# A change to a kernel

A Trainium2 kernel in raw Bass. Each change is traced through the code before it is run; then its result is given, and at the end why.

## The inputs

From the reference program:

~~~python
kernel_name = 'mk_prb_d1_jaxref_r8_3da866'
~~~

The reference program's inputs, by name, type and shape:

~~~text
L0_attn_x: float32 [16, 256, 128]
L0_attn_in_proj_w: float32 [4, 384, 128]
L0_attn_in_proj_b: float32 [4, 384]
L0_attn_out_proj_w: float32 [4, 128, 128]
L0_attn_out_proj_b: float32 [4, 128]
L0_attn_ffn1_w: float32 [4, 512, 128]
L0_attn_ffn1_b: float32 [4, 512]
L0_attn_ffn2_w: float32 [4, 128, 512]
L0_attn_ffn2_b: float32 [4, 128]
L0_attn_ln1_w: float32 [4, 128]
L0_attn_ln1_b: float32 [4, 128]
L0_attn_ln2_w: float32 [4, 128]
L0_attn_ln2_b: float32 [4, 128]
L0_attn_final_w: float32 [128]
L0_attn_final_b: float32 [128]
L0_ffn_router_prob: float32 [4, 256, 4]
L0_ffn_norm_w: float32 [128]
L0_ffn_norm_b: float32 [128]
L0_ffn_q_w: float32 [128, 128]
L0_ffn_q_b: float32 [128]
L0_ffn_k_w: float32 [128, 128]
L0_ffn_k_b: float32 [128]
L0_ffn_v_w: float32 [128, 128]
L0_ffn_v_b: float32 [128]
L0_ffn_o_w: float32 [128, 128]
L0_ffn_o_b: float32 [128]
~~~

## The kernel

This version passes the check below. Parts that the changes do not touch are left out, as marked.

~~~python
from contextlib import ExitStack
import numpy as np
import concourse.bass as bass
from concourse import mybir
F32 = mybir.dt.float32
F32R = mybir.dt.float32r
BF16 = mybir.dt.bfloat16
ALU = mybir.AluOpType
ACT = mybir.ActivationFunctionType
AX = mybir.AxisListType
P = 128
BATCH, T, D = 16, 256, 128
NT = T // P
LAYERS, FF = 4, 512
NF = FF // P
EPS = 1e-5
GROUPS = 4
# ... lines 18 to 20 left out
MAX_ROW = 127
MASKED = -1e30
A_Q, A_K, A_V, A_BV, A_BQ, A_BK, A_LNW, A_LNB, A_COLS = 0, 128, 256, 384, 512, 513, 514, 515, 516
C_O, C_BO, C_W1, C_W2, C_B2, C_LNW, C_LNB, C_B1, C_COLS = 0, 128, 256, 768, 1280, 1408, 1409, 1410, 1414
CF_COLS = 256
class Plan:
    def __init__(self, name, heads, causal, feed_forward, rounds):
        self.name, self.heads, self.causal, self.feed_forward, self.rounds = name, heads, causal, feed_forward, rounds
        self.dh = D // heads
        self.hg = heads // GROUPS
        self.scale = float(np.float32((self.dh if causal else D) ** -0.5))
        self.max_chunks = NT * self.hg // 2
# ... lines 33 to 89 stand in the diff
    eng.wait_ge(sem, value)
# ... lines 91 to 105 stand in the diff
            return ctx.enter_context(nc.sbuf_tensor(name, shape, dt))
        def ps(name, shape):
            return ctx.enter_context(nc.psum_tensor(name, shape, F32))
        def sem(name):
            return ctx.enter_context(nc.semaphore(name))
        state = sb("state", [P, BATCH, NT, D])
        rest = sb("rest", [P, BATCH, NT, D])
        wa = {"F": sb("wa_f", [P, A_COLS]), "L": sb("wa_l", [P, A_COLS])}
        wc = {"F": sb("wc_f", [P, CF_COLS]), "L": sb("wc_l", [P, C_COLS])}
# ... lines 115 to 117 left out
        qbd = {"L": sb("qbd_l", [P, 2, ENCODER.heads, T], F32R), "F": sb("qbd_f", [P, 2, EXPERT.heads, T], F32R)}
        kst = {"L": sb("kst_l", [P, 2, GROUPS, T], F32R), "F": sb("kst_f", [P, 2, GROUPS, T], F32R)}
        probs = sb("probs", [P, GROUPS, 3, 512])
        vst = {"L": sb("vst_l", [P, 2, NT, 2, 8, 32]), "F": sb("vst_f", [P, 2, NT, 1, 8, 32])}
# ... lines 122 to 133 left out
        hi = sb("hi", [P, 2, 2 * T], F32R)
        lo = sb("lo", [P, 2, 2 * T], F32R)
        negm = sb("negm", [P, 2, NT, 16])
        negt = sb("negt", [16, 2, NT, P], F32R)
        ost = sb("ost", [P, 2, 2, T])
# ... lines 139 to 147 left out
        identb = sb("identb", [P, P], BF16)
        maskf = sb("maskf", [P, 2, P])
        maskb = sb("maskb", [P, 2, P], BF16)
        masktf = sb("masktf", [P, 4, P])
        masktb = sb("masktb", [P, 4, P], BF16)
# ... lines 153 to 160 stand in the diff
        s_initv = sem("s_initv")
        s_rows = sem("s_rows")
        s_stats = sem("s_stats")
        s_mv = sem("s_mv")
        s_eps = sem("s_eps")
        s_rstd = sem("s_rstd")
        s_norm = sem("s_norm")
# ... lines 168 to 174 stand in the diff
        block = ctx.enter_context(nc.Block())
        @block.sync
        def _(sp):
# ... lines 178 to 183 left out
            for dst, src in ((wa["F"], wa_f), (wc["F"], wc_f), (fin, fin_w), (seg_rows, seg_in), (seg_cols, seg_out)):
                sp.dma_start(dst[:], src).then_inc(s_w, 16)
            sp.wait_ge(s_initv, 3)
            sp.dma_start(rq, rows_q[:, 2048:4096]).then_inc(s_rows, 16)
            def keep_parts(q, dmas, u, r, s):
                sc = split[s]
# ... lines 190 to 201 stand in the diff
                qd = qbd[plan.name][:, s].bitcast(F32).rearrange("p (g i) t -> p g i t", g=GROUPS)
                kd = kst[plan.name][:, s].bitcast(F32)
                for rep in range(3):
                    ks = sc[PARTS[1][rep]].rearrange("(g r) c t -> c r g t", g=GROUPS)[1]
                    sp.dma_start(kd[CH * rep:CH * rep + CH, :, :], ks).then_inc(q.stk[s], 16)
                    qs = sc[PARTS[0][rep]].rearrange("(g i d) c t -> c i d g t", g=GROUPS, i=plan.hg)[0]
# ... lines 208 to 267 stand in the diff
                    sp.wait_ge(s_final, 2 * m + s + 1)
                    sp.dma_start(ov[2 * m + s], fo[:, s, :, :]).then_inc(s_store[s], 16)
            for s in range(2):
                sp.wait_ge(s_store[s], 16 * BATCH // 2)
        @block.gpsimd
        def _(pool):
# ... lines 274 to 287 left out
            pool.tensor_copy(masktb[:], masktf[:]).then_inc(s_init, 1)
# ... lines 289 to 293 left out
            def inverse_deviation(q, stage, u, s):
# ... lines 295 to 297 left out
                settle(pool, passed_pool)
# ... lines 299 to 322 stand in the diff
                                last = pool.tensor_tensor(xb[:, s, t, :], state[:, bt, t, :], wc["L"][:, C_BO:C_BO + D], ALU.add)
                            last.then_inc(q.c_xb, 1)
                        else:
                            pool.wait_ge(s_norm, u + 1)
                            wait_past(pool, q.c_done, u - 1)
                            settle(pool, passed_pool)
                            pool.tensor_tensor(xb[:, s, :, :], state[:, u, :, :], rest[:, u, :, :], ALU.add)\
                                .then_inc(q.c_xb, 1)
                    elif step == "op" and plan.feed_forward:
                        inverse_deviation(q, "C", u, s)
                        wait_past(pool, q.c_done, BATCH + u - 1)
                        settle(pool, passed_pool)
                        for t in range(NT):
                            last = pool.tensor_tensor(xb2[:, s, t, :], state[:, u % BATCH, t, :], wc["L"][:, C_B2:C_B2 + D], ALU.add)
# ... lines 337 to 345 stand in the diff
            init = [0]
# ... lines 347 to 379 left out
                initial(dve.tensor_copy(kst["L"][ALIBI_ROW:P, s, :, :].rearrange("p g t -> p (g t)"), rk))
                initial(dve.tensor_copy(kst["F"][ALIBI_ROW:P, s, :, :].rearrange("p g t -> p (g t)"), rkf))
# ... lines 382 to 389 left out
            dve.wait_ge(s_w, 16 * 5)
# ... lines 391 to 396 stand in the diff
                dve.wait_ge(done, u + 1)
                settle(dve, passed_dve)
# ... lines 399 to 410 left out
            def split_queries_and_keys(plan, q, u, r, s):
                w = wa[plan.name]
                dve.wait_ge(q.a_qk, u + 1)
                wait_past(dve, q.a_lo, u - 1)
                dve.tensor_scalar(y[:, s, 0:T], dense[0][:, 0:T], w[:, A_BQ:A_BQ + 1], plan.scale, ALU.add, ALU.mult)\
                   .then_inc(q.a_y, 1)
# ... lines 417 to 424 stand in the diff
                wait_past(dve, q.b_pv, GROUPS * (u - 1))
                bias = wa[plan.name][:, A_BV:A_BV + D]
                halves = 2 if plan.causal else 1
                for h in range(halves):
                    width = D // halves
                    for t in range(NT):
                        i0 = dense[1][:, t * D + h * width:t * D + (h + 1) * width].rearrange("p (h d) -> p h d", d=plan.dh)
                        i1 = bias[:, h * width:(h + 1) * width].rearrange("p (h d) -> p h d", d=plan.dh)
# ... lines 433 to 452 stand in the diff
                dve.wait_ge(q.c_ot, u + 1)
                dve.reciprocal(rec[:, s, 0:slots], v[:, :, plan.dh]).then_inc(q.c_rec, 1)
                dve.wait_ge(q.c_rec, u + 1)
                wait_past(dve, q.c_at, u - 1)
# ... lines 457 to 469 stand in the diff
                            dve.wait_ge(q.c_done, u + 1)
# ... lines 471 to 478 stand in the diff
                        split_queries_and_keys(plan, q, u, r, s)
# ... lines 480 to 494 stand in the diff
                        if plan.feed_forward:
# ... lines 496 to 508 stand in the diff
                            dve.tensor_tensor(rest[:, bt, :, :], tmp[:, s, :, :], xb[:, s, :, :], ALU.add).then_inc(q.c_done, 1)
                    elif step == "xt2":
                        normalise(q, "C", u, s, state[:, bt])
                    elif step == "f2":
                        dve.wait_ge(q.c_f2, u + 1)
# ... lines 514 to 525 stand in the diff
            weight = fin[:, 0, :].unsqueeze(1).to_broadcast([P, NT, D])
            bias = fin[:, 1, :].unsqueeze(1).to_broadcast([P, NT, D])
            def finish(m, s):
# ... lines 529 to 534 left out
                dve.wait_ge(s_norm, BATCH + 3 * b + 1)
                dve.tensor_tensor(tmp[:, s, :, :], tmp[:, s, :, :], weight, ALU.mult).then_inc(s_norm, 1)
                dve.tensor_tensor(rest[:, b, :, :], rest[:, b, :, :], bias, ALU.add).then_inc(s_norm, 1)
                dve.wait_ge(s_norm, BATCH + 3 * b + 3)
# ... lines 539 to 544 left out
                    finish(m, s)
# ... lines 546 to 599 stand in the diff
                            if f % 2 == 0:
# ... lines 601 to 612 stand in the diff
                for k, src in enumerate(sources):
# ... lines 614 to 698 stand in the diff
                            for i in range(plan.hg):
                                if plan.causal:
                                    col, lead = i, half_ == 0 and kt == 0
                                    q0 = P * kt
                                    src = (probs[:, g[0], i // 2, (i % 2) * T:(i % 2 + 1) * T] if kt == 0 else
# ... lines 704 to 706 left out
                                else:
                                    col, lead, q0 = 2 * half_ + i, kt == 0, 0
# ... lines 709 to 743 stand in the diff
                                                 start=True, stop=True)
# ... lines 745 to 751 stand in the diff
                                                 wc["L"][:, C_W2 + f * D:C_W2 + (f + 1) * D], start=(f == 0),
# ... lines 753 to 770 stand in the diff
            pe.wait_ge(s_w, 16 * 5)
            run(EXPERT)
            pe.wait_ge(S["F"].c_done, BATCH)
# ... lines 774 to 797 left out
def kernel(**inputs):
# ... lines 799 to 806 left out
    wa, wc = [], []
# ... lines 808 to 829 left out
    for name, a in named.items():
        a = np.ascontiguousarray(a)
        arrays[f"in_{name}"] = a
        args.append(nc.dram_tensor(f"in_{name}", a.shape, mybir.dt.from_np(a.dtype), kind="ExternalInput").ap())
# ... lines 834 to 837 left out
~~~

## The check

Each version is built for the chip and then run in the instruction-level simulator with its race detector on. The run must end, and the outputs must be finite and agree with the reference within bounds. A version can fail by a data race, a semaphore race, a deadlock, NaN or inf, wrong values, a read of memory that it has not written, or a refusal by the build. The simulator fills memory that was never written with NaN and refuses most reads of bytes that still belong to an earlier tile.

## Change 1, to the kernel above

~~~diff
--- before.py
+++ after.py
@@ -33,57 +33,83 @@
         self.exp_chunks = 3 if causal else 2
         self.slot = 16 if causal else 32
         self.stack_dmas = 3 * self.hg + 3
-        self.a_jobs = {"xt": 1, "qk": 0, "v": 1}
-        self.c_jobs = {"ot": 0, "at": 1, "op": 0}
-        if feed_forward:
-            self.c_jobs.update({"xt2": 1, "f1a": 0, "f1b": 1, "f2": 0})
-    def steps(self, a=True, b=True, c=True):
-        late = [("ot", "C", 0), ("ot", "C", 1), ("at", "C", 0), ("at", "C", 1), ("op", "C", 0), ("op", "C", 1)]
+        self.units = 2 * rounds
+    def slot_steps(self, s):
+        out = [("negt", s)]
         if self.feed_forward:
-            late += [("xt2", "C", 0), ("f1", "C", 0), ("xt2", "C", 1), ("f1", "C", 1), ("f2", "C", 0), ("f2", "C", 1)]
-        if not c:
-            late = []
-        out = []
-        if b:
-            maxes = [("max", "B", s, g) for s in range(2) for g in range(GROUPS)]
-            per = -(-len(late) // 7) if late else 0
-            for k, m in enumerate(maxes):
-                out.append(m)
-                if k == 4:
-                    out.append(("negt", "B", 0))
-                out += late[:per]
-                late = late[per:]
-        out += late
-        ahead = [("ln", "A", 0), ("ln", "A", 1), ("xt", "A", 0), ("qk", "A", 0), ("xt", "A", 1), ("qk", "A", 1)]
-        behind = [[("v", "A", s), ("stack", "A", s)] for s in range(2)]
-        if not a:
-            ahead, behind = [], [[], []]
-        if not b:
-            return out + ahead + behind[0] + behind[1]
-        out += ahead[:4] + [("negt", "B", 1)] + ahead[4:]
-        order = [(s, g) for s in range(2) for g in range(GROUPS)]
-        for k, (s, g) in enumerate(order):
-            out.append(("exp", "B", s, g))
-            if k:
-                out.append(("pv", "B", *order[k - 1]))
-            if k == GROUPS:
-                out += behind[0]
-        return out + [("pv", "B", *order[-1])] + behind[1]
+            out += [("f1", s - 2), ("f2", s - 2)]
+        out.append(("ln", s + 2))
+        between = [[("ot", s - 1)], [("at", s - 1), ("xt", s + 2)], [("op", s - 1), ("qk", s + 2)],
+                   [("xt2", s - 1)] if self.feed_forward else []]
+        for g in range(GROUPS):
+            for ch in range(max(self.exp_chunks, self.max_chunks)):
+                if ch < self.exp_chunks:
+                    out.append(("exp", s, g, ch))
+                if ch < self.max_chunks:
+                    out.append(("max", s + 1, g, ch))
+            if g:
+                out.append(("pv", s, g - 1))
+            out += between[g]
+        return out + [("pv", s, GROUPS - 1), ("v", s + 2), ("stack", s + 2)]
+    def steps(self, n):
+        for step, off, *g in self.slot_steps(0) + self.slot_steps(1):
+            u = 2 * n + off
+            if not isinstance(n, int) or 0 <= u < self.units:
+                yield step, u, off % 2, n + off // 2, g, off
 EXPERT = Plan("F", 8, False, False, BATCH // 2)
 ENCODER = Plan("L", 16, True, True, LAYERS * BATCH // 2)
-class Sems:
-    NAMES = (
-        "a_stats a_mv a_eps a_rstd a_xn a_xt a_xnt a_mask a_qk a_v a_y a_hi a_lo a_vst "
-        "b_max b_red b_nt b_negt b_s b_exp b_pv "
-        "c_ost c_ot c_rec c_attn c_at c_attnt c_op c_xb c_add c_add2 c_stats c_mv c_eps c_rstd c_xn2 c_xt2 c_xn2t "
-        "c_f1 c_gelu c_f2 c_xb2 c_done wa wc wa_ok wc_ok bank0 bank1"
-    ).split()
-    BY_SLOT = "scr stk nmax".split()
-    def __init__(self, nc, ctx, plan):
-        for name in self.NAMES:
-            self.__dict__[name] = ctx.enter_context(nc.semaphore(f"{plan.name}_{name}"))
-        for name in self.BY_SLOT:
-            self.__dict__[name] = [ctx.enter_context(nc.semaphore(f"{plan.name}_{name}{s}")) for s in range(2)]
+class Semaphores:
+    def __init__(self, sem, name):
+        self.a_stats = sem(f"{name}_a_stats")
+        self.a_mv = sem(f"{name}_a_mv")
+        self.a_eps = sem(f"{name}_a_eps")
+        self.a_rstd = sem(f"{name}_a_rstd")
+        self.a_xn = sem(f"{name}_a_xn")
+        self.a_xt = sem(f"{name}_a_xt")
+        self.a_xnt = sem(f"{name}_a_xnt")
+        self.a_mask = sem(f"{name}_a_mask")
+        self.a_qk = sem(f"{name}_a_qk")
+        self.a_v = sem(f"{name}_a_v")
+        self.a_y = sem(f"{name}_a_y")
+        self.a_hi = sem(f"{name}_a_hi")
+        self.a_lo = sem(f"{name}_a_lo")
+        self.a_vst = sem(f"{name}_a_vst")
+        self.b_max = sem(f"{name}_b_max")
+        self.b_red = sem(f"{name}_b_red")
+        self.b_nt = sem(f"{name}_b_nt")
+        self.b_negt = sem(f"{name}_b_negt")
+        self.b_s = sem(f"{name}_b_s")
+        self.b_exp = sem(f"{name}_b_exp")
+        self.b_pv = sem(f"{name}_b_pv")
+        self.c_ost = sem(f"{name}_c_ost")
+        self.c_ot = sem(f"{name}_c_ot")
+        self.c_rec = sem(f"{name}_c_rec")
+        self.c_attn = sem(f"{name}_c_attn")
+        self.c_at = sem(f"{name}_c_at")
+        self.c_attnt = sem(f"{name}_c_attnt")
+        self.c_op = sem(f"{name}_c_op")
+        self.c_xb = sem(f"{name}_c_xb")
+        self.c_add = sem(f"{name}_c_add")
+        self.c_add2 = sem(f"{name}_c_add2")
+        self.c_stats = sem(f"{name}_c_stats")
+        self.c_mv = sem(f"{name}_c_mv")
+        self.c_eps = sem(f"{name}_c_eps")
+        self.c_rstd = sem(f"{name}_c_rstd")
+        self.c_xn2 = sem(f"{name}_c_xn2")
+        self.c_xt2 = sem(f"{name}_c_xt2")
+        self.c_xn2t = sem(f"{name}_c_xn2t")
+        self.c_f1 = sem(f"{name}_c_f1")
+        self.c_gelu = sem(f"{name}_c_gelu")
+        self.c_f2 = sem(f"{name}_c_f2")
+        self.c_xb2 = sem(f"{name}_c_xb2")
+        self.c_done = sem(f"{name}_c_done")
+        self.wa = sem(f"{name}_wa")
+        self.wc = sem(f"{name}_wc")
+        self.wa_ok = sem(f"{name}_wa_ok")
+        self.wc_ok = sem(f"{name}_wc_ok")
+        self.parts = [sem(f"{name}_parts{s}") for s in range(2)]
+        self.stk = [sem(f"{name}_stk{s}") for s in range(2)]
+        self.nmax = [sem(f"{name}_nmax{s}") for s in range(2)]
 def wait_past(eng, sem, value):
     if isinstance(value, int) and value <= 0:
         return
@@ -91,15 +117,13 @@
 def settle(eng, passed):
     eng.sem_inc(passed, 1)
 def rounds_of(eng, plan, body):
-    body(-1, True, False, False)
-    body(0, True, True, False)
-    body(1, True, True, True)
+    body(-1)
+    body(0)
+    body(1)
     with eng.Fori(2, plan.rounds - 1) as n:
-        body(n, True, True, True)
-    body(plan.rounds - 1, False, True, True)
-    body(plan.rounds, False, False, True)
-def round_of(stage, n):
-    return n + {"A": 1, "B": 0, "C": -1}[stage]
+        body(n)
+    body(plan.rounds - 1)
+    body(plan.rounds)
 def build(nc, x_in, wa_l, wc_l, wa_f, wc_f, fin_w, rows_q, rows_k, rows_kf, seg_in, seg_out, out):
     with ExitStack() as ctx:
         def sb(name, shape, dt=F32):
@@ -153,8 +177,8 @@
         split = nc.dram_tensor("split", [2, 2, P, 2, T], F32, kind="Internal").ap()
         dense = [ps("dense0", [P, 512]), ps("dense1", [P, 512])]
         mxp = ps("mxp", [P, 2, 512])
-        exp_ps = ps("exp_ps", [P, 2, 512])
-        pvp = ps("pvp", [P, 2, 512])
+        exp_ps = ps("exp_ps", [P, 3, 512])
+        pvp = ps("pvp", [P, 512])
         s_x = sem("s_x")
         s_w = sem("s_w")
         s_init = sem("s_init")
@@ -168,7 +192,7 @@
         s_final = sem("s_final")
         s_store = [sem(f"s_store{s}") for s in range(2)]
         passed_dve, passed_pool, passed_sp = sem("passed_dve"), sem("passed_pool"), sem("passed_sp")
-        S = {p.name: Sems(nc, ctx, p) for p in (EXPERT, ENCODER)}
+        S = {p.name: Semaphores(sem, p.name) for p in (EXPERT, ENCODER)}
         rq = hid[0:32, :, :, :].rearrange("p a b c -> p (a b c)")
         rk = y[0:32, :, :].rearrange("p a b -> p (a b)")
         rkf = ost[0:32, :, :, :].rearrange("p a b c -> p (a b c)")
@@ -190,12 +214,12 @@
                 wait_past(sp, q.stk[s], 16 * dmas * r)
                 settle(sp, passed_sp)
                 sp.wait_ge(q.a_hi, u + 1)
-                sp.dma_start(sc[0].rearrange("p c t -> p (c t)"), hi[:, s, :].bitcast(F32)).then_inc(q.scr[s], 16)
+                sp.dma_start(sc[0].rearrange("p c t -> p (c t)"), hi[:, s, :].bitcast(F32)).then_inc(q.parts[s], 16)
                 sp.wait_ge(q.a_lo, u + 1)
-                sp.dma_start(sc[1].rearrange("p c t -> p (c t)"), lo[:, s, :].bitcast(F32)).then_inc(q.scr[s], 16)
+                sp.dma_start(sc[1].rearrange("p c t -> p (c t)"), lo[:, s, :].bitcast(F32)).then_inc(q.parts[s], 16)
             def stack_queries_and_keys(plan, q, u, r, s):
                 sc = split[s]
-                sp.wait_ge(q.scr[s], 32 * (r + 1))
+                sp.wait_ge(q.parts[s], 32 * (r + 1))
                 settle(sp, passed_sp)
                 wait_past(sp, q.b_s, plan.exp_chunks * GROUPS * (u - 1))
                 settle(sp, passed_sp)
@@ -208,60 +232,62 @@
                     for i in range(plan.hg):
                         r0 = CH * rep + plan.dh * i
                         sp.dma_start(qd[r0:r0 + plan.dh, :, i, :], qs[i]).then_inc(q.stk[s], 16)
-            def steps(plan, n, a, b, c):
-                q = S[plan.name]
-                for step, stage, s, *_ in plan.steps(a, b, c):
-                    r = round_of(stage, n)
-                    u = 2 * r + s
-                    if step == "qk":
-                        keep_parts(q, plan.stack_dmas, u, r, s)
-                    elif step == "stack":
-                        stack_queries_and_keys(plan, q, u, r, s)
-                    elif step == "negt":
-                        sp.wait_ge(q.b_negt, u + 1)
-                        sp.dma_start(qbd[plan.name][MAX_ROW:MAX_ROW + 1, s, :, :].bitcast(F32),
-                                     negt[0:plan.heads, s, :, :].bitcast(F32)).then_inc(q.nmax[s], 16)
-            rounds_of(sp, EXPERT, lambda n, a, b, c: steps(EXPERT, n, a, b, c))
+            def share(plan, q, step, u, s, r):
+                if step == "qk":
+                    keep_parts(q, plan.stack_dmas, u, r, s)
+                elif step == "stack":
+                    stack_queries_and_keys(plan, q, u, r, s)
+                elif step == "negt":
+                    sp.wait_ge(q.b_negt, u + 1)
+                    sp.dma_start(qbd[plan.name][MAX_ROW:MAX_ROW + 1, s, :, :].bitcast(F32),
+                                 negt[0:plan.heads, s, :, :].bitcast(F32)).then_inc(q.nmax[s], 16)
+            def expert_round(n):
+                for step, u, s, r, *_ in EXPERT.steps(n):
+                    share(EXPERT, S["F"], step, u, s, r)
+            rounds_of(sp, EXPERT, expert_round)
             q, per = S["L"], BATCH // 2
             sp.dma_start(wa["L"][:], wa_l[0]).then_inc(q.wa, 16)
             sp.wait_ge(S["F"].c_done, BATCH)
             sp.wait_ge(q.wa, 16)
-            def encoder_round(n, a=True, b=True, c=True):
-                if a:
-                    sp.sem_inc(q.wa_ok, 1)
-                if c:
-                    sp.sem_inc(q.wc_ok, 1)
-                steps(ENCODER, n, a, b, c)
+            def load_a(layer):
+                sp.wait_ge(q.a_vst, BATCH * layer)
+                settle(sp, passed_sp)
+                sp.dma_start(wa["L"][:], wa_l[layer]).then_inc(q.wa, 16)
+                sp.wait_ge(q.wa, 16 * (layer + 1))
+                settle(sp, passed_sp)
             def load_c(layer):
                 sp.wait_ge(q.c_done, BATCH * (layer + 1))
                 settle(sp, passed_sp)
                 sp.dma_start(wc["L"][:], wc_l[layer]).then_inc(q.wc, 16)
                 sp.wait_ge(q.wc, 16 * (layer + 1))
                 settle(sp, passed_sp)
-            def load_a(layer):
-                sp.wait_ge(q.a_vst, BATCH * layer)
-                settle(sp, passed_sp)
-                sp.dma_start(wa["L"][:], wa_l[layer]).then_inc(q.wa, 16)
-                sp.wait_ge(q.wa, 16 * (layer + 1))
-                settle(sp, passed_sp)
-            def layer_rounds(layer, last):
+            def encoder_round(n, first_of=None):
+                sp.sem_inc(q.wa_ok, 1)
+                for step, u, s, r, *_ in ENCODER.steps(n):
+                    share(ENCODER, q, step, u, s, r)
+                    if step == "negt":
+                        if first_of is not None and s == 1:
+                            load_c(first_of)
+                        sp.sem_inc(q.wc_ok, 1)
+            def layer_rounds(layer, last=False):
                 with sp.Fori(1, per - 1) as j:
                     encoder_round(per * layer + j)
                 if not last:
                     load_a(layer + 1)
-                encoder_round(per * layer + per - 1, a=not last)
-            encoder_round(-1, b=False, c=False)
-            encoder_round(0, c=False)
-            load_c(0)
-            layer_rounds(0, False)
+                encoder_round(per * layer + per - 1)
+            encoder_round(-1)
+            encoder_round(0, first_of=0)
+            encoder_round(1)
+            with sp.Fori(2, per - 1) as j:
+                encoder_round(j)
+            load_a(1)
+            encoder_round(per - 1)
             with sp.Fori(1, LAYERS - 1) as layer:
-                encoder_round(per * layer)
-                load_c(layer)
-                layer_rounds(layer, False)
-            encoder_round(per * (LAYERS - 1))
-            load_c(LAYERS - 1)
-            layer_rounds(LAYERS - 1, True)
-            encoder_round(per * LAYERS, a=False, b=False)
+                encoder_round(per * layer, first_of=layer)
+                layer_rounds(layer)
+            encoder_round(per * (LAYERS - 1), first_of=LAYERS - 1)
+            layer_rounds(LAYERS - 1, last=True)
+            sp.sem_inc(q.wc_ok, 1)
             ov = out.rearrange("b (t p) d -> b p t d", p=P)
             with sp.Fori(0, BATCH // 2) as m:
                 for s in range(2):
@@ -299,24 +325,21 @@
                 pool.tensor_scalar(veps[:, k, s, :], mv[:, k, s, :, 1], EPS, None, ALU.add).then_inc(eps, 1)
                 pool.wait_ge(eps, u + 1)
                 pool.tensor_tensor(rstd[:, k, s, :], veps[:, k, s, :], half[:, 0:NT], ALU.pow).then_inc(done, 1)
-            def steps(plan, n, a, b, c):
+            def steps(plan, n):
                 q = S[plan.name]
-                for step, stage, s, *g in plan.steps(a, b, c):
-                    r = round_of(stage, n)
-                    u = 2 * r + s
+                for step, u, s, r, g, _ in plan.steps(n):
                     if step == "ln":
                         inverse_deviation(q, "A", u, s)
                     elif step == "qk":
                         pool.wait_ge(q.a_hi, u + 1)
-                        wait_past(pool, q.scr[s], 32 * r)
+                        wait_past(pool, q.parts[s], 32 * r)
                         pool.tensor_tensor(lo[:, s, :], y[:, s, :], hi[:, s, :].bitcast(F32), ALU.subtract)\
                             .then_inc(q.a_lo, 1)
                     elif step == "ot":
                         if plan.causal:
                             bt = u % BATCH
                             pool.wait_ge(q.c_done, u + 1)
-                            if s == 0:
-                                pool.wait_ge(q.wc_ok, n)
+                            pool.wait_ge(q.wc_ok, u + 1)
                             wait_past(pool, q.c_add, u - 1)
                             settle(pool, passed_pool)
                             for t in range(NT):
@@ -337,9 +360,9 @@
                         last.then_inc(q.c_xb2, 1)
             inverse_deviation_of_all(1)
             pool.wait_ge(s_w, 16 * 5)
-            rounds_of(pool, EXPERT, lambda n, a, b, c: steps(EXPERT, n, a, b, c))
+            rounds_of(pool, EXPERT, lambda n: steps(EXPERT, n))
             pool.wait_ge(S["F"].c_done, BATCH)
-            rounds_of(pool, ENCODER, lambda n, a, b, c: steps(ENCODER, n, a, b, c))
+            rounds_of(pool, ENCODER, lambda n: steps(ENCODER, n))
             inverse_deviation_of_all(2)
         @block.vector
         def _(dve):
@@ -391,6 +414,7 @@
             def statistics(q, stage, u, s, source):
                 k = "AC".index(stage)
                 done, ready = (q.a_stats, q.a_mv) if stage == "A" else (q.c_stats, q.c_mv)
+                settle(dve, passed_dve)
                 for t in range(NT):
                     last = dve.bn_stats(stats[:, k, s, t, :], source[:, t, :])
                 last.then_inc(done, 1)
@@ -417,8 +441,7 @@
                 dve.tensor_scalar(y[:, s, T:2 * T], dense[0][:, T:2 * T], w[:, A_BK:A_BK + 1], None, ALU.add)\
                    .then_inc(q.a_y, 1)
                 dve.wait_ge(q.a_y, 2 * (u + 1))
-                dve.sem_inc(q.bank0, 1)
-                wait_past(dve, q.scr[s], 32 * r)
+                wait_past(dve, q.parts[s], 32 * r)
                 dve.tensor_copy(hi[:, s, :], y[:, s, :]).then_inc(q.a_hi, 1)
             def place_values(plan, q, u, s):
                 dve.wait_ge(q.a_v, u + 1)
@@ -433,20 +456,17 @@
                         o = vst[plan.name][:, s, t, h, :, plan.slot * h:plan.slot * h + plan.dh]
                         last = dve.tensor_tensor(o, i0, i1, ALU.add)
                 last.then_inc(q.a_vst, 1)
-                dve.wait_ge(q.a_vst, u + 1)
-                dve.sem_inc(q.bank1, 1)
-            def maxima(plan, q, u, s, g):
-                for ch in range(plan.max_chunks):
-                    c = GROUPS * plan.max_chunks * u + plan.max_chunks * g + ch
-                    qt, pair = ch % NT, ch // NT
-                    dve.wait_ge(q.b_max, c + 1)
-                    if g == 0 and ch == 0:
-                        wait_past(dve, q.b_nt, u - 1)
-                    keys = P if plan.causal and qt == 0 else T
-                    h0 = plan.hg * g + 2 * pair
-                    dve.tensor_reduce(negm[:, s, qt, h0:h0 + 2],
-                                      mxp[:, ch % 2, :].rearrange("p (h t) -> p h t", h=2)[:, :, 0:keys],
-                                      AX.X, ALU.max, negate=True).then_inc(q.b_red, 1)
+            def maxima(plan, q, u, s, g, ch):
+                c = plan.max_chunks * (GROUPS * u + g) + ch
+                qt, pair = ch % NT, ch // NT
+                dve.wait_ge(q.b_max, c + 1)
+                if g == 0 and ch == 0:
+                    wait_past(dve, q.b_nt, u - 1)
+                keys = P if plan.causal and qt == 0 else T
+                h0 = plan.hg * g + 2 * pair
+                dve.tensor_reduce(negm[:, s, qt, h0:h0 + 2],
+                                  mxp[:, ch % 2, :].rearrange("p (h t) -> p h t", h=2)[:, :, 0:keys],
+                                  AX.X, ALU.max, negate=True).then_inc(q.b_red, 1)
             def divide_by_sums(plan, q, u, s):
                 slots = P // plan.slot * 4
                 v = dense[0][:, :].rearrange("p (a c) -> p a c", c=plan.slot)
@@ -457,13 +477,9 @@
                 r = rec[:, s, 0:slots].unsqueeze(2).to_broadcast([P, slots, plan.dh])
                 o = attn[:, s, :, :].rearrange("p t (a d) -> p (t a) d", d=plan.dh)
                 dve.tensor_tensor(o, v[:, :, 0:plan.dh], r, ALU.mult).then_inc(q.c_attn, 1)
-                dve.wait_ge(q.c_attn, u + 1)
-                dve.sem_inc(q.bank0, 1)
-            def steps(plan, n, a, b, c):
+            def steps(plan, n):
                 q = S[plan.name]
-                for step, stage, s, *g in plan.steps(a, b, c):
-                    r = round_of(stage, n)
-                    u = 2 * r + s
+                for step, u, s, r, g, _ in plan.steps(n):
                     bt = u % BATCH if plan.causal else u
                     if step == "ln":
                         if plan.causal:
@@ -471,8 +487,10 @@
                         else:
                             dve.wait_ge(s_norm, u + 1)
                         statistics(q, "A", u, s, state[:, bt])
+                    elif step == "xt":
                         normalise(q, "A", u, s, state[:, bt])
-                    elif step == "xt" and not plan.causal:
+                        if plan.causal:
+                            continue
                         dve.wait_ge(q.a_xnt, u + 1)
                         dve.tensor_tensor(xnt[:, 0, s, :], xnt[:, 0, s, :], seg_rows[:], ALU.mult).then_inc(q.a_mask, 1)
                     elif step == "qk":
@@ -480,15 +498,13 @@
                     elif step == "v":
                         place_values(plan, q, u, s)
                     elif step == "max":
-                        maxima(plan, q, u, s, g[0])
+                        maxima(plan, q, u, s, *g)
                     elif step == "ot":
                         divide_by_sums(plan, q, u, s)
                     elif step == "at" and not plan.causal:
                         dve.wait_ge(q.c_at, u + 1)
                         wait_past(dve, q.c_op, u - 1)
                         dve.tensor_tensor(attnt[:, s, :], dense[1][:, 0:T], seg_rows[:], ALU.mult).then_inc(q.c_attnt, 1)
-                        dve.wait_ge(q.c_attnt, u + 1)
-                        dve.sem_inc(q.bank1, 1)
                     elif step == "op":
                         projected = dense[0][:, 0:T].rearrange("p (t d) -> p t d", t=NT)
                         dve.wait_ge(q.c_op, u + 1)
@@ -496,13 +512,11 @@
                             dve.wait_ge(q.c_xb, u + 1)
                             dve.tensor_tensor(state[:, bt, :, :], projected, xb[:, s, :, :], ALU.add).then_inc(q.c_add, 1)
                             dve.wait_ge(q.c_add, u + 1)
-                            dve.sem_inc(q.bank0, 1)
                             statistics(q, "C", u, s, state[:, bt])
                         else:
                             bias = wc["F"][:, C_BO:C_BO + D].unsqueeze(1).to_broadcast([P, NT, D])
                             dve.tensor_tensor(tmp[:, s, :, :], projected, bias, ALU.add).then_inc(q.c_add, 1)
                             dve.wait_ge(q.c_add, u + 1)
-                            dve.sem_inc(q.bank0, 1)
                             dve.tensor_tensor(tmp[:, s, :, :], tmp[:, s, :, :], seg_cols[:], ALU.mult).then_inc(q.c_add2, 1)
                             dve.wait_ge(q.c_add2, u + 1)
                             dve.wait_ge(q.c_xb, u + 1)
@@ -514,12 +528,10 @@
                         dve.wait_ge(q.c_xb2, u + 1)
                         dve.tensor_tensor(state[:, bt, :, :], dense[0][:, 0:T].rearrange("p (t d) -> p t d", t=NT),
                                           xb2[:, s, :, :], ALU.add).then_inc(q.c_done, 1)
-                        dve.wait_ge(q.c_done, BATCH + u + 1)
-                        dve.sem_inc(q.bank0, 1)
-            rounds_of(dve, EXPERT, lambda n, a, b, c: steps(EXPERT, n, a, b, c))
+            rounds_of(dve, EXPERT, lambda n: steps(EXPERT, n))
             dve.wait_ge(S["F"].c_done, BATCH)
             dve.memset(rec[:, 0, 0:1], 0.0).then_inc(S["L"].c_done, BATCH)
-            rounds_of(dve, ENCODER, lambda n, a, b, c: steps(ENCODER, n, a, b, c))
+            rounds_of(dve, ENCODER, lambda n: steps(ENCODER, n))
             dve.wait_ge(S["L"].c_done, BATCH * (LAYERS + 1))
             stats_of_all(state, 2)
             dve.wait_ge(s_rstd, 2)
@@ -546,54 +558,42 @@
         @block.scalar
         def _(act):
             act.wait_ge(s_w, 16 * 5)
-            def steps(plan, n, a, b, c):
+            def steps(plan, n):
                 q = S[plan.name]
-                for step, stage, s, *g in plan.steps(a, b, c):
-                    r = round_of(stage, n)
-                    u = 2 * r + s
+                for step, u, s, r, g, _ in plan.steps(n):
                     if step == "xt":
                         w = wa[plan.name]
                         act.wait_ge(q.a_xt, u + 1)
                         wait_past(act, q.a_v, u - 1)
                         act.activation(xnt[:, 0, s, :], dense[1][:, 0:T], ACT.Identity, bias=w[:, A_LNB:A_LNB + 1],
                                        scale=w[:, A_LNW:A_LNW + 1]).then_inc(q.a_xnt, 1)
-                        act.wait_ge(q.a_xnt, u + 1)
-                        act.sem_inc(q.bank1, 1)
                     elif step == "negt":
                         act.wait_ge(q.b_nt, u + 1)
                         wait_past(act, q.nmax[s], 16 * r)
                         act.activation(negt[0:plan.heads, s, :, :],
                                        dense[1][0:plan.heads, 0:T].rearrange("p (t c) -> p t c", t=NT),
                                        ACT.Copy).then_inc(q.b_negt, 1)
-                        act.wait_ge(q.b_negt, u + 1)
-                        act.sem_inc(q.bank1, 1)
                     elif step == "exp":
-                        G = GROUPS * u + g[0]
-                        wait_past(act, q.b_pv, G - GROUPS + 1)
-                        for ch in range(plan.exp_chunks):
-                            e = plan.exp_chunks * G + ch
-                            act.wait_ge(q.b_s, e + 1)
-                            bank = (plan.exp_chunks * (GROUPS * s + g[0]) + ch) % 2
-                            act.activation(probs[:, g[0], ch, :], exp_ps[:, bank, :], ACT.Exp).then_inc(q.b_exp, 1)
+                        G, ch = GROUPS * u + g[0], g[1]
+                        if ch == 0:
+                            wait_past(act, q.b_pv, G - GROUPS + 1)
+                        act.wait_ge(q.b_s, plan.exp_chunks * G + ch + 1)
+                        act.activation(probs[:, g[0], ch, :], exp_ps[:, ch, :], ACT.Exp).then_inc(q.b_exp, 1)
                     elif step == "pv" and g[0] == GROUPS - 1:
                         act.wait_ge(q.b_pv, GROUPS * (u + 1))
                         wait_past(act, q.c_ot, u - 1)
-                        act.activation(ost[:, s, :, :].rearrange("p r t -> p (r t)"), pvp[:, s, :], ACT.Copy)\
+                        act.activation(ost[:, s, :, :].rearrange("p r t -> p (r t)"), pvp[:, :], ACT.Copy)\
                            .then_inc(q.c_ost, 1)
                     elif step == "at" and plan.causal:
                         act.wait_ge(q.c_at, u + 1)
                         wait_past(act, q.c_op, u - 1)
                         act.activation(attnt[:, s, :], dense[1][:, 0:T], ACT.Copy).then_inc(q.c_attnt, 1)
-                        act.wait_ge(q.c_attnt, u + 1)
-                        act.sem_inc(q.bank1, 1)
                     elif step == "xt2":
                         w = wc["L"]
                         act.wait_ge(q.c_xt2, u + 1)
                         wait_past(act, q.c_f1, 2 * (u - 1))
                         act.activation(xnt[:, 1, s, :], dense[1][:, 0:T], ACT.Identity, bias=w[:, C_LNB:C_LNB + 1],
                                        scale=w[:, C_LNW:C_LNW + 1]).then_inc(q.c_xn2t, 1)
-                        act.wait_ge(q.c_xn2t, u + 1)
-                        act.sem_inc(q.bank1, 1)
                     elif step == "f1":
                         wait_past(act, q.c_f2, u - 1)
                         for f in range(NF):
@@ -601,12 +601,9 @@
                                 act.wait_ge(q.c_f1, 2 * u + f // 2 + 1)
                             act.activation(hid[:, s, f, :], dense[f // 2][:, (f % 2) * T:(f % 2 + 1) * T], ACT.Gelu,
                                            bias=wc["L"][:, C_B1 + f:C_B1 + f + 1]).then_inc(q.c_gelu, 1)
-                            if f % 2:
-                                act.wait_ge(q.c_gelu, NF * u + f + 1)
-                                act.sem_inc((q.bank0, q.bank1)[f // 2], 1)
-            rounds_of(act, EXPERT, lambda n, a, b, c: steps(EXPERT, n, a, b, c))
+            rounds_of(act, EXPERT, lambda n: steps(EXPERT, n))
             act.wait_ge(S["F"].c_done, BATCH)
-            rounds_of(act, ENCODER, lambda n, a, b, c: steps(ENCODER, n, a, b, c))
+            rounds_of(act, ENCODER, lambda n: steps(ENCODER, n))
         @block.tensor
         def _(pe):
             def transposes(out_bank, sources, done):
@@ -614,85 +611,80 @@
                     width = src.shape[0]
                     last = pe.transpose(out_bank[0:src.shape[1], k * width:(k + 1) * width], src, ident[:, :])
                 last.then_inc(done, 1)
-            def steps(plan, n, a, b, c, before):
+            def steps(plan, n, read):
                 q = S[plan.name]
-                jobs = [0, 0]
-                def dense_free(bank):
-                    wait_past(pe, (q.bank0, q.bank1)[bank], before[bank] + jobs[bank])
-                    jobs[bank] += 1
-                for step, stage, s, *g in plan.steps(a, b, c):
-                    r = round_of(stage, n)
-                    u = 2 * r + s
+                def dense_job(bank, sem, count, unit_offset):
+                    if read[bank] is not None:
+                        before, per_round, constant = read[bank]
+                        pe.wait_ge(before, per_round * n + constant)
+                    read[bank] = (sem, 2 * count, count * (unit_offset + 1))
+                for step, u, s, r, g, off in plan.steps(n):
                     if step == "xt":
-                        if plan.causal and s == 0:
+                        if plan.causal:
                             pe.wait_ge(q.wa_ok, n + 2)
                         pe.wait_ge(q.a_xn, u + 1)
-                        dense_free(1)
+                        dense_job(1, q.a_xnt, 1, off)
                         transposes(dense[1], [xn[:, 0, s, t, :] for t in range(NT)], q.a_xt)
                     elif step == "qk":
                         w = wa[plan.name]
                         pe.wait_ge(q.a_xnt if plan.causal else q.a_mask, u + 1)
-                        dense_free(0)
+                        dense_job(0, q.a_y, 2, off)
                         for k, col in enumerate((A_Q, A_K)):
                             last = pe.matmul(dense[0][:, k * T:(k + 1) * T], w[:, col:col + D], xnt[:, 0, s, :],
                                              start=True, stop=True)
                         last.then_inc(q.a_qk, 1)
                     elif step == "v":
                         w = wa[plan.name]
-                        dense_free(1)
+                        dense_job(1, q.a_vst, 1, off)
                         for t in range(NT):
                             last = pe.matmul(dense[1][:, t * D:(t + 1) * D], xnt[:, 0, s, t * P:(t + 1) * P],
                                              w[:, A_V:A_V + D], start=True, stop=True)
                         last.then_inc(q.a_v, 1)
                     elif step == "max":
-                        if g[0] == 0:
+                        ch = g[1]
+                        if g == [0, 0]:
                             pe.wait_ge(q.stk[s], 16 * plan.stack_dmas * (r + 1))
-                        for ch in range(plan.max_chunks):
-                            cc = plan.max_chunks * (GROUPS * u + g[0]) + ch
-                            wait_past(pe, q.b_red, cc - 1)
-                            qt, pair = ch % NT, ch // NT
-                            for k in range(2):
-                                h = plan.hg * g[0] + 2 * pair + k
-                                last = pe.matmul(mxp[:, ch % 2, k * T:(k + 1) * T],
-                                                 qbd[plan.name][0:MAX_ROW, s, h, qt * P:(qt + 1) * P],
-                                                 kst[plan.name][0:MAX_ROW, s, g[0], :],
-                                                 start=(k == 0), stop=True, skip_group_check=True)
-                            if plan.causal:
-                                o = mxp[:, ch % 2, :].rearrange("p (h t) -> p h t", h=2)[:, :, qt * P:(qt + 1) * P]
-                                last = pe.matmul(o, identb[:, :], maskb[:, :, :], start=False, stop=True,
-                                                 skip_group_check=True)
-                            last.then_inc(q.b_max, 1)
+                        wait_past(pe, q.b_red, plan.max_chunks * (GROUPS * u + g[0]) + ch - 1)
+                        qt, pair = ch % NT, ch // NT
+                        for k in range(2):
+                            h = plan.hg * g[0] + 2 * pair + k
+                            last = pe.matmul(mxp[:, ch % 2, k * T:(k + 1) * T],
+                                             qbd[plan.name][0:MAX_ROW, s, h, qt * P:(qt + 1) * P],
+                                             kst[plan.name][0:MAX_ROW, s, g[0], :],
+                                             start=(k == 0), stop=True, skip_group_check=True)
+                        if plan.causal:
+                            o = mxp[:, ch % 2, :].rearrange("p (h t) -> p h t", h=2)[:, :, qt * P:(qt + 1) * P]
+                            last = pe.matmul(o, identb[:, :], maskb[:, :, :], start=False, stop=True,
+                                             skip_group_check=True)
+                        last.then_inc(q.b_max, 1)
                     elif step == "negt":
                         pe.wait_ge(q.b_red, GROUPS * plan.max_chunks * (u + 1))
-                        dense_free(1)
+                        dense_job(1, q.b_negt, 1, off)
                         transposes(dense[1], [negm[:, s, t, 0:plan.heads] for t in range(NT)], q.b_nt)
                     elif step == "exp":
-                        if g[0] == 0:
+                        ch, h0 = g[1], plan.hg * g[0]
+                        if g == [0, 0]:
                             pe.wait_ge(q.nmax[s], 16 * (r + 1))
-                        for ch in range(plan.exp_chunks):
-                            e = plan.exp_chunks * (GROUPS * u + g[0]) + ch
-                            wait_past(pe, q.b_exp, e - 1)
-                            bank = (plan.exp_chunks * (GROUPS * s + g[0]) + ch) % 2
-                            h0 = plan.hg * g[0]
-                            if not plan.causal:
-                                kt, rhs = ch, qbd["F"][:, s, h0:h0 + 2, :]
-                            elif ch < 2:
-                                kt, rhs = 0, qbd["L"][:, s, h0 + 2 * ch:h0 + 2 * ch + 2, :]
-                            else:
-                                kt, rhs = 1, qbd["L"][:, s, h0:h0 + 4, P:T]
-                            last = pe.matmul(exp_ps[:, bank, :], kst[plan.name][:, s, g[0], kt * P:(kt + 1) * P], rhs,
-                                             start=True, stop=True, skip_group_check=True)
-                            if plan.causal:
-                                heads = 4 if kt else 2
-                                o = exp_ps[:, bank, :].rearrange("p (h t) -> p h t", h=heads)[:, :, 0:P]
-                                last = pe.matmul(o, identb[:, :], masktb[:, 0:heads, :], start=False, stop=True,
-                                                 skip_group_check=True)
-                            last.then_inc(q.b_s, 1)
+                        wait_past(pe, q.b_exp, plan.exp_chunks * (GROUPS * u + g[0] - 1) + ch + 1)
+                        if not plan.causal:
+                            kt, rhs = ch, qbd["F"][:, s, h0:h0 + 2, :]
+                        elif ch < 2:
+                            kt, rhs = 0, qbd["L"][:, s, h0 + 2 * ch:h0 + 2 * ch + 2, :]
+                        else:
+                            kt, rhs = 1, qbd["L"][:, s, h0:h0 + 4, P:T]
+                        last = pe.matmul(exp_ps[:, ch, :], kst[plan.name][:, s, g[0], kt * P:(kt + 1) * P], rhs,
+                                         start=True, stop=True, skip_group_check=True)
+                        if plan.causal:
+                            heads = 4 if kt else 2
+                            o = exp_ps[:, ch, :].rearrange("p (h t) -> p h t", h=heads)[:, :, 0:P]
+                            last = pe.matmul(o, identb[:, :], masktb[:, 0:heads, :], start=False, stop=True,
+                                             skip_group_check=True)
+                        last.then_inc(q.b_s, 1)
                     elif step == "pv":
                         G = GROUPS * u + g[0]
                         if g[0] == 0:
                             pe.wait_ge(q.a_vst, u + 1)
-                            wait_past(pe, q.c_ost, u - 1)
+                            wait_past(pe, q.c_ost, u)
                         pe.wait_ge(q.b_exp, plan.exp_chunks * (G + 1))
                         region, half_ = g[0] // 2, g[0] % 2
                         for kt in range(NT):
@@ -709,35 +701,35 @@
                                     src = probs[:, g[0], kt, i * T:(i + 1) * T]
                                     v = vst["F"][:, s, kt, 0, 4 * region + col, :]
                                     fin_ = kt == NT - 1
-                                last = pe.matmul(pvp[32 * col:32 * col + 32, s, region * T + q0:(region + 1) * T], v, src,
+                                last = pe.matmul(pvp[32 * col:32 * col + 32, region * T + q0:(region + 1) * T], v, src,
                                                  start=lead, stop=fin_, skip_group_check=True,
                                                  tile_position=(0, 32 * col))
                         last.then_inc(q.b_pv, 1)
                     elif step == "ot":
-                        if plan.causal and s == 0:
-                            pe.wait_ge(q.wc_ok, n)
                         pe.wait_ge(q.c_ost, u + 1)
-                        dense_free(0)
+                        dense_job(0, q.c_attn, 1, off)
                         transposes(dense[0], [ost[:, s, r, t * P:(t + 1) * P] for t in range(NT) for r in range(2)], q.c_ot)
                     elif step == "at":
                         pe.wait_ge(q.c_attn, u + 1)
-                        dense_free(1)
+                        dense_job(1, q.c_attnt, 1, off)
                         transposes(dense[1], [attn[:, s, t, :] for t in range(NT)], q.c_at)
                     elif step == "op":
+                        if plan.causal:
+                            pe.wait_ge(q.wc_ok, u + 1)
                         pe.wait_ge(q.c_attnt, u + 1)
-                        dense_free(0)
+                        dense_job(0, q.c_add, 1, off)
                         for t in range(NT):
                             last = pe.matmul(dense[0][:, t * D:(t + 1) * D], attnt[:, s, t * P:(t + 1) * P],
                                              wc[plan.name][:, C_O:C_O + D], start=True, stop=True)
                         last.then_inc(q.c_op, 1)
                     elif step == "xt2":
                         pe.wait_ge(q.c_xn2, u + 1)
-                        dense_free(1)
+                        dense_job(1, q.c_xn2t, 1, off)
                         transposes(dense[1], [xn[:, 1, s, t, :] for t in range(NT)], q.c_xt2)
                     elif step == "f1":
                         pe.wait_ge(q.c_xn2t, u + 1)
                         for k in range(2):
-                            dense_free(k)
+                            dense_job(k, q.c_gelu, NF, off)
                             for f in range(2 * k, 2 * k + 2):
                                 last = pe.matmul(dense[k][:, (f % 2) * T:(f % 2 + 1) * T],
                                                  wc["L"][:, C_W1 + f * P:C_W1 + (f + 1) * P], xnt[:, 1, s, :],
@@ -745,7 +737,7 @@
                             last.then_inc(q.c_f1, 1)
                     elif step == "f2":
                         pe.wait_ge(q.c_gelu, NF * (u + 1))
-                        dense_free(0)
+                        dense_job(0, q.c_done, 1, off + BATCH)
                         for t in range(NT):
                             for f in range(NF):
                                 last = pe.matmul(dense[0][:, t * D:(t + 1) * D], hid[:, s, f, t * P:(t + 1) * P],
@@ -753,18 +745,12 @@
                                                  stop=(f == NF - 1))
                         last.then_inc(q.c_f2, 1)
             def run(plan):
-                def jobs(bank, a, b, c):
-                    return 2 * (a * list(plan.a_jobs.values()).count(bank) + b * bank
-                                + c * list(plan.c_jobs.values()).count(bank))
-                def body(n, a, b, c):
-                    if isinstance(n, int):
-                        kinds = [(True, False, False), (True, True, False)] + [(True, True, True)] * (plan.rounds - 2)
-                        kinds += [(False, True, True)]
-                        before = [sum(jobs(k, *x) for x in kinds[:n + 1]) for k in range(2)]
-                    else:
-                        before = [jobs(k, True, False, False) + jobs(k, True, True, False)
-                                  + (n - 1) * jobs(k, True, True, True) for k in range(2)]
-                    steps(plan, n, a, b, c, before)
+                read = [None, None]
+                def body(n):
+                    steps(plan, n, read)
+                    for k in range(2):
+                        before, per_round, constant = read[k]
+                        read[k] = (before, per_round, constant - per_round)
                 rounds_of(pe, plan, body)
             pe.wait_ge(s_init, 10)
             pe.wait_ge(s_initv, init_count)
~~~

### Trace

**Step 1. Hunks in order.**
- `Plan`: job tables go. `slot_steps` and `steps(n)` yield (step, u, s, r, g, off), with `units` 16 (F) or 64 (L).
- `Semaphores`: same names without bank0/bank1; `scr` becomes `parts`.
- `rounds_of`: the flags go.
- PSUM: `exp_ps` gets 3 banks, `pvp` gets 1.
- SP: new round walk. `wc_ok` is raised per `negt`, and `load_c` moves inside round `per*layer`.
- Pool: `ot` waits `wc_ok` at u + 1.
- DVE: `settle` in `statistics`, `normalise` moved to `xt`, `maxima` per chunk, bank increments removed.
- ACT: exp per chunk, bank = ch, single-bank `pvp`.
- PE: `dense_job` replaces `dense_free`; `wc_ok` is waited in `op` at u + 1.

**Step 2. Unit ranges.** Round -1 gives u = off - 2, so only off 2 and 3 pass: ln, xt, qk, v, stack for units 0 and 1, and in slot 1 `max` of unit 0, after stack 0. Round 0: negt 0, exp 0, max 1; then negt 1, exp 1, max 2, ot/at/op/xt2 of 0. Round 1 adds f1/f2 of 0 and 1. The Fori ends at rounds - 2, where the largest u is 2(rounds - 2) + 3 = units - 1. Round `rounds` holds f1/f2 of units-2, ot..xt2 of units-1, then its f1/f2. Every unit gets each step once, and r = n + off//2 satisfies u = 2r + s.

**Step 3. PSUM space.** dense 2 + mxp 2 + exp_ps 3 + pvp 1 = 8 banks of 2 KiB. It fits exactly. Semaphores are about 52 per plan and, with the others, below the 256 on the core, of which some are reserved.

**Step 4. Does `dense_job` wait for the right reader?** It stores `(sem, 2 * count, count * (unit_offset + 1))`; evaluated at n this is count·(2n + off + 1) = count·(u+1). At a round's end per_round is subtracted, so at n + 1 the value is unchanged. The round 1 tail and the Fori tail leave the same jobs (bank 0: qk of off 3; bank 1: v of off 3), so one traced expression serves all trips. `a_y` counts 2 per unit, `c_gelu` 4, and `c_done` has off + 16 for the initial `BATCH`. The final reader's completion is what each counts, so the removed bank0/bank1 increments are replaced.

**Step 5. Does one `pvp` bank collide?** PE's pv g = 0 waits `c_ost` ≥ u, the ACT copy of unit u-1, which ACT issues in the preceding slot. Both accesses are ordered. For u = 0 the wait is skipped, with nothing earlier in its plan to protect.

**Step 6. exp banks.** PE waits `b_exp` ≥ ec·(G-1) + ch + 1, exactly the exp of group G-1, chunk ch, the former occupant of bank ch. `probs[g]` is reused after `b_pv` ≥ G - 3, once per group at ch 0, which covers the later chunks on ACT's FIFO. Closed.

**Step 7. mxp and operands.** Chunk c waits `b_red` ≥ c - 1, so reduction c-2 is done; chunk counts 2 or 4 are even, so banks alternate. Restacking of u waits `b_s` ≥ ec·4·(u-1), meaning units up to u-2 have left qbd/kst; their maxima came earlier on PE. vst: `b_pv` ≥ 4(u-1) does the same.

**Step 8. DVE order with `xt`.** The expert `xt` waits `a_xnt` on DVE. PE reaches xt after max(s+1) chunks of g = 1, pv g 0 and at, all earlier in DVE's own sequence too. Every engine walks one common order, and the waits of `xt` are for earlier steps of it or earlier parts of the same step, so no cycle arises here. The bodies of `normalise` and part of `inverse_deviation` are left out.

**Step 9. `wa` reload.** Round n increments first, giving n + 2, and PE waits n + 2. Units 16, 17 fall in round 7; `load_a(1)` waits `a_vst` ≥ 16, reached by v of unit 15 in round 6, and precedes the increment of round 7. Later layers follow the same counts. ACT and DVE read wa only behind PE results. This holds.

**Step 10. `wc` reload: what value announces the load?** SP code:
`if first_of is not None and s == 1: load_c(first_of)`
`sp.sem_inc(q.wc_ok, 1)`
Round -1 has no negt. Round 0: negt 0 has s = 0, no load, and wc_ok becomes 1. Negt 1: load_c(0), and wc_ok becomes 2. In general negt u leaves u + 1; the load of layer l sits before the increment to 16l + 2.
The first consumer is unit 16l, in slot 16l + 1: Pool `ot` and PE `op` both wait `wc_ok` ≥ u + 1 = 16l + 1. That value is reached by negt 16l, one increment before the load. For layer 0 the waits need only 1. The trailing `sp.sem_inc(q.wc_ok, 1)` after round 31 raises the total to 65, a value no u + 1 wait needs (unit 63 wants 64).

**Step 11. Does anything else order the load before these reads?** Pool ot(0): `c_done` ≥ 1 (already 16), the satisfied `wc_ok`, `c_add` skipped, settle, then it reads `wc["L"][:, C_BO:C_BO + D]`. Before it in slot 1 is only ln of unit 3, fed by DVE statistics. PE op(0) waits `c_attnt` and the dense_job, and behind exp(1) waits `nmax[1]` ≥ 16, whose DMA SP issues before load_c. None depends on `q.wc` or on wc_ok = 2. The load itself moves 128·1414·4 bytes, about 724 KB; the Trainium skill on DMA says only the full semaphore count means the data landed, and a DMA of that size takes several µs by its fit. Pool needs only small instructions after negt 1, so its read can fall before or inside the transfer. The two are unordered on every schedule.

**Step 12. Other layers.** For l = 1, `load_c(1)` waits `c_done` ≥ 32 (f2 of unit 15, slot 17). Pool ot(16) needs `wc_ok` ≥ 17, given by negt 16, so it too is unordered against the DMA. PE op(16) sits behind f2(15), not behind the load; its read of C_O is likewise unprotected. Unit 16l + 1 waits 16l + 2 and is safe.

**Step 13. Deadlock from load_c?** f1/f2 of 16l-1 need no wc_ok and nothing from SP after negt 16l+1. None arises.

**Step 14. Weighing.** The off-by-one between the `wc_ok` waits and the load's increment leaves a DMA write of `wc["L"]` unordered with the Pool add, and with PE's op, of unit 0 and of each layer's first unit. That conflict is certain as a race. In layer 0 the bytes were never written before, so the same read might instead be reported as unwritten memory; that depends on timing. The forecast is a data race on `wc["L"]`, met first at Pool `ot` of encoder unit 0.

Verdict before the run: it fails with a data race (chance of passing: 4 in 100).

### Result

The version read memory that it had not written, or went out of bounds.

~~~text
RuntimeError: Attempt to read data for sbuf tensor wc_l (id: 11) accessed memory that's uninitialized
~~~

## Trying a fix

Steps 10, 11 and 14 found this fault. The message's `wc_l` is `wc["L"]`: encoder unit 0 waits only for `wc_ok` 1, while `load_c(0)` precedes the increment to 2. Both waits, Pool `ot` and PE `op`, need u + 2, as the trailing increment to 65 allows.

~~~diff
--- before.py
+++ after.py
@@ -340,5 +340,5 @@
                             bt = u % BATCH
                             pool.wait_ge(q.c_done, u + 1)
-                            pool.wait_ge(q.wc_ok, u + 1)
+                            pool.wait_ge(q.wc_ok, u + 2)
                             wait_past(pool, q.c_add, u - 1)
                             settle(pool, passed_pool)
@@ -716,5 +716,5 @@
                     elif step == "op":
                         if plan.causal:
-                            pe.wait_ge(q.wc_ok, u + 1)
+                            pe.wait_ge(q.wc_ok, u + 2)
                         pe.wait_ge(q.c_attnt, u + 1)
                         dense_job(0, q.c_add, 1, off)
~~~

Unit 16l now waits for 16l + 2, raised only after `load_c(l)` has seen its full `q.wc` count. Unit 63 wants 65, the exact total. No cycle arises: unit 16l - 1 needs only 16l + 1, raised before the load, and its f1 and f2 need nothing later from SP. The remaining risk is a second fault further on, in buffer reuse around the moved `normalise` or other left-out lines; a pass is likelier. Chance of passing: 82 in 100.

The patched version passed the check.

The run confirms that both u + 2 waits together pass the check; neither hunk was tested alone, and the patched version was not run on a chip. The patch cures the fault and keeps the change. Units that are not a layer's first now also wait for SP to issue the `negt` DMA of unit u + 1, or for the trailing increment at unit 63. The printed lines show no further `wc_ok` wait to mend.

## Why change 1 failed

The rule is in the code: a wait that announces a load must need an increment that follows the load. In the kernel before the change, the readers of a layer's first unit waited for `n`, in round `per * layer + 1`, and SP raised the count to that value only after `load_c(layer)` had returned. Neither the Pool reader's `c_done` wait, which for unit 0 the initial `BATCH` already meets, nor any printed earlier fill covers the gap.

A chip could be harmed (not run): nothing holds the read back, and the DMA page says only the full semaphore count means that data landed. Later layers could use old or partial weights.

The trace in hindsight. Steps 10 and 11 found the real cause, and their counts hold. Step 14 went wrong in ranking. It said that the same read "might instead be reported as unwritten memory" but put the race first, taking for granted that the race report would come first.

The printed text pointed the other way. Layer 0 is the first fill of `wc["L"]`, and the check refuses a read of unwritten memory. Step 11 had already found that Pool's read can fall before the transfer. An early read there meets empty bytes; only from layer 1 on does it meet old weights, where a race is the natural report.

The trace named no second fault, and the patched version showed none in the check.

To carry over. When a counter that announces a reload is changed from once per round to once per unit, compute its value just before each load and after the first increment that follows the load, and check that the first reader waits for at least the latter, unless something else orders it after the load. If that load is the buffer's first fill, weigh a read of unwritten memory ahead of a race report.
